# A change to a kernel

A Trainium2 kernel in raw Bass. Each change is traced through the code before it is run; then its result is given, and at the end why.

## The inputs

From the reference program:

~~~python
kernel_name = 'mk_xattn_ffn_d1_seqx_r8_f024b9'
~~~

The reference program's inputs, by name, type and shape:

~~~text
x: float32 [8, 256, 256]
ctx_512: float32 [8, 64, 64]
L0_xattn_Wq: float32 [256, 256]
L0_xattn_Wkv_expand: float32 [512, 64]
L0_xattn_Wout: float32 [256, 256]
L0_ffn_w1: float32 [1024, 256]
L0_ffn_g1: float32 [256]
L0_ffn_w2: float32 [1024, 256]
L0_ffn_g2: float32 [256]
L0_ffn_w3: float32 [256, 1024]
L0_ffn_g3: float32 [1024]
~~~

## The kernel

This version passes the check below. Parts that the changes do not touch are left out, as marked.

~~~python
import concourse.bass as bass
from concourse import mybir
from contextlib import ExitStack
fp32 = mybir.dt.float32
bf16 = mybir.dt.bfloat16
i16 = mybir.dt.int16
ALU = mybir.AluOpType
ACT = mybir.ActivationFunctionType
AX = mybir.AxisListType
P = 128
ROUND = 1.5 * 2.0 ** 23
INT_BIAS = 0x4080
MASKED = -1.0e36
CLIP = 1e-4
def need(engine, semaphore, value):
    if isinstance(value, int) and value <= 0:
        return
    engine.wait_ge(semaphore, value)
def build_program(nc, x_d, xT_d, ctxT_d, wqT_d, wkvT_d, woutT_d, w1T_d, g1_d, w2T_d, g2_d, w3T_d, g3_d, out_d):
    B, S, D = x_d.shape
    L, _, _, SK = ctxT_d.shape
    H = g3_d.shape[0]
    NH = 16
    HD = D // NH
    TB = S // P
    DC = D // P
    HC = H // P
    HPC = NH // DC
    PR = HPC // 2
    BD = TB * D
    NT = B * TB
    WN = H * D // P
    BLK = WN // P
    stack = ExitStack()
    with stack:
        def sb(name, shape, dt=fp32):
            return stack.enter_context(nc.sbuf_tensor(name, shape, dt))
        def bank(name, columns=512):
            return stack.enter_context(nc.psum_tensor(name, [P, columns], fp32))
        def sem(name):
            return stack.enter_context(nc.semaphore(name))
# ... lines 42 to 69 left out
        probs = sb("probs", [P, TB, NH * SK])
# ... lines 71 to 101 left out
        scores_done, max_ready, shifted, probs_ready, sums_ready, recip_ready = map(sem, (
            "scores_done", "max_ready", "shifted", "probs_ready", "sums_ready", "recip_ready"))
        recip_wide, half_of_set, half_ready = sem("recip_wide"), sem("half_of_set"), sem("half_ready")
        pT_done, pT_ready, pv_done, rT_done, rT_ready, attnT_ready = map(sem, (
            "pT_done", "pT_ready", "pv_done", "rT_done", "rT_ready", "attnT_ready"))
# ... lines 107 to 111 left out
        AHEAD = 6
        def from_(b, first):
            return not isinstance(b, int) or b >= first
        def late(b):
            return isinstance(b, int) and AHEAD <= b < B
        def live(b):
            return not isinstance(b, int) or b < B
# ... lines 119 to 160 left out
        up1_done, up2_done, gate_ready, hh_ready, sq_ready, c_ready, cm_ready = map(sem, (
            "up1_done", "up2_done", "gate_ready", "hh_ready", "sq_ready", "c_ready", "cm_ready"))
        bound_ready, w_down_ready, ms_ready, r_ready, mh_ready, rmh_ready, qsh_ready, dqh_ready = map(sem, (
            "bound_ready", "w_down_ready", "ms_ready", "r_ready", "mh_ready", "rmh_ready", "qsh_ready", "dqh_ready"))
        qh_ready, hT_done, hT_ready, down_done, y_ready = map(sem, (
            "qh_ready", "hT_done", "hT_ready", "down_done", "y_ready"))
        stored = (sem("stored_even"), sem("stored_odd"))
        last_c_ready = sem("last_c_ready")
        def low_half(ap):
            return ap.bitcast(bf16).rearrange("p (n two) -> p n two", two=2)[:, :, 0]
        def schedule(engine, slot):
            for T in range(1, 3 * TB):
                slot(T, T % TB, T // TB)
            with engine.Fori(3, B - 2) as j:
                for t in range(TB):
                    slot(TB * j + t, t, j)
            for T in range(NT - 2 * TB, NT + 3):
                slot(T, T % TB, T // TB)
        def live_tile(T):
            return not isinstance(T, int) or 0 <= T < NT
        def last_tile(T):
            return isinstance(T, int) and T == NT - 1
        def tile_cols(b, t, n=D):
            return bass.ds(b * BD + t * D, n)
        with nc.Block() as block:
            @block.sync
            def _(sp):
                def load_x(b0, n):
                    return sp.dma_start(
                        x_sb[:, b0 * BD:(b0 + n) * BD].rearrange("p (n d) -> p n d", d=D),
                        x_d[b0:b0 + n].rearrange("b (t p) d -> p (b t) d", p=P))
                def load_xT(b0, n):
                    return sp.dma_start(xT[:, b0:b0 + n, :, :], xT_d[:, b0:b0 + n, :, :])
# ... lines 194 to 196 left out
                def load_w(i, w):
                    sp.dma_start(w_in[:, i * WN:(i + 1) * WN], w).then_inc(w_ld[i], 16)
# ... lines 199 to 208 left out
                def store(T, t):
                    need(sp, y_ready, T + 1)
                    sp.dma_start(out_d.rearrange("b s d -> (b s) d")[bass.ds(T * P, P), :],
                                 y[:, t, :]).then_inc(stored[t], 16)
# ... lines 213 to 218 left out
            def _(pool):
# ... lines 220 to 241 left out
                                base=SK - 1, pattern=[[0, 1]], channel_multiplier=-1)
                g.affine_select(out=key_half[:, 1:2], in_=key_half[:, 1:2], compare_op=ALU.is_ge, fill=0.0,
                                base=-SK, pattern=[[0, 1]], channel_multiplier=1)
                pool.wait_ge(ones_set, 5)
                g.affine_select(out=head_of[:], in_=head_of[:], compare_op=ALU.is_ge, fill=0.0, base=HD - 1,
                                pattern=[[HD, HPC]], channel_multiplier=-1).then_inc(const_set, 1)
                def row_scales(wave, b, n):
                    cols = slice(b * TB, (b + n) * TB)
                    pool.wait_ge(stats_done, b + n)
                    g.tensor_tensor(out=ln_ve[:, cols], in0=ln_mv[:, cols, 1], in1=ln_eps[:, cols],
                                    op=ALU.add).then_inc(ve_done, 1)
                    pool.wait_ge(ve_done, wave)
                    g.tensor_tensor(out=ln_rstd[:, cols], in0=ln_ve[:, cols], in1=neg_half[:, cols],
                                    op=ALU.pow).then_inc(rstd_done, 1)
                def keys(b):
                    need(pool, scores_done, b)
                    g.tensor_tensor(
                        out=k_pair[:], in0=kT[:, :, bass.ds(b * SK, SK)].unsqueeze(2).to_broadcast([P, DC, 2, SK]),
                        in1=half_of[:].unsqueeze(1).unsqueeze(3).to_broadcast([P, DC, 2, SK]),
                        op=ALU.mult).then_inc(kp_ready, 1)
                def values(b):
                    need(pool, pv_done, b)
                    v = v_all[:].rearrange("p b d -> p (b d)")[:, bass.ds(b * D, D)]
                    g.tensor_tensor(
                        out=v_pair[:], in0=v.rearrange("p (n h d) -> p n h d", h=2, d=HD),
                        in1=key_half[:].unsqueeze(1).unsqueeze(3).to_broadcast([P, 2 * PR, 2, HD]),
                        op=ALU.mult).then_inc(vp_ready, 1)
                pool.wait_ge(const_set, 3)
                row_scales(1, 0, 1)
                pool.wait_ge(kT_set, 2)
                pool.wait_ge(half_of_set, 1)
                keys(0)
                row_scales(2, 1, 2)
                keys(1)
                pool.wait_ge(v_set, 1)
                values(0)
                ath_step = [0]
                def step(instruction):
                    ath_step[0] += 1
                    instruction.then_inc(ath_steps, 1)
                    pool.wait_ge(ath_steps, ath_step[0])
                sq, poly, log, diff = (w_tmp[:, n, :] for n in range(4))
                def arctanh_terms():
                    pool.wait_ge(ws_ready, 1)
                    step(g.tensor_scalar(w_ln[:, 0, :], w_s[:], 1.0, None, ALU.add))
                    g.tensor_scalar(w_ln[:, 1, :], w_s[:], -1.0, 1.0, ALU.mult, ALU.add).then_inc(ln_in, 1)
                    step(g.tensor_tensor(out=sq, in0=w_s[:], in1=w_s[:], op=ALU.mult))
                    step(g.tensor_scalar(poly, sq, 2.0 / 13, 2.0 / 11, ALU.mult, ALU.add))
                    for n in (9, 7, 5, 3, 1):
                        step(g.tensor_tensor(out=poly, in0=poly, in1=sq, op=ALU.mult))
                        step(g.tensor_scalar(poly, poly, 2.0 / n, None, ALU.add))
                    step(g.tensor_tensor(out=poly, in0=poly, in1=w_s[:], op=ALU.mult))
                def log_branch():
                    pool.wait_ge(ln_out, 1)
                    pool.wait_ge(small_ready, 1)
                    step(g.tensor_tensor(out=log, in0=w_ln[:, 0, :], in1=w_ln[:, 1, :], op=ALU.subtract))
                    step(g.tensor_tensor(out=diff, in0=poly, in1=log, op=ALU.subtract))
                    step(g.tensor_tensor(out=diff, in0=diff, in1=w_small[:], op=ALU.mult))
                    step(g.tensor_tensor(out=diff, in0=log, in1=diff, op=ALU.add))
                    g.tensor_scalar(w_ath[:], diff, 0.5 / 127, None, ALU.mult).then_inc(ath_ready, 1)
                    pool.wait_ge(ath_ready, 1)
                    g.tensor_scalar(w_down[:], w_ath[:, 2:3], CLIP / 127, None, ALU.mult).then_inc(w_down_ready, 1)
                def half_sums(b):
                    need(pool, sums_ready, b)
                    for t in range(TB):
                        need(pool, probs_ready, 2 * b + t + 1)
                        e = probs[:, t, :].rearrange("p (n h k) -> p n h k", h=2, k=SK // 2)
                        last = g.tensor_tensor(out=half_sum[:, t, :, :], in0=e[:, :, 0, :], in1=e[:, :, 1, :],
                                               op=ALU.add)
                    last.then_inc(half_ready, 1)
                def factor(b):
                    need(pool, b_stats, b + 1)
                    g.tensor_tensor(out=fb_ve[:], in0=fb_mv[:, :, 1], in1=one_eps[:], op=ALU.mult).then_inc(b_ve, 1)
                    need(pool, b_ve, 2 * b + 1)
                    g.tensor_tensor(out=fb_ve[:], in0=fb_ve[:], in1=eps_eps[:], op=ALU.add).then_inc(b_ve, 1)
                    need(pool, b_ve, 2 * b + 2)
                    g.tensor_tensor(out=fb_a[:, bass.ds(b * TB, TB)], in0=fb_ve[:], in1=neg_half[:, 0:TB],
                                    op=ALU.pow).then_inc(b_a, 1)
                    need(pool, b_a, b + 1)
                    g.tensor_tensor(out=fb_bound[:], in0=fb_a[:, bass.ds(b * TB, TB)], in1=over_clip[:],
                                    op=ALU.mult).then_inc(fbb_ready, 1)
                def token_scale(b):
                    need(pool, rmx_ready, b + 1)
                    need(pool, fbb_ready, b + 1)
                    need(pool, qx_ready, 2 * b)
                    for t in range(TB):
                        last = g.tensor_scalar(qs_x[:, t, :], rm_x[:, t, :], 127.0, fb_bound[:, t:t + 1], ALU.mult, ALU.min)
                    last.then_inc(qsx_ready, 1)
                def scaled(b):
                    need(pool, xc_ready, b + 1)
                    need(pool, qx_ready, 2 * b)
                    for t in range(TB):
                        last = g.tensor_tensor(out=u[:, t, :, :],
                                               in0=xc[:, t, :].unsqueeze(1).to_broadcast([P, 2, D]),
                                               in1=g12[:], op=ALU.mult)
                    last.then_inc(u_ready, 1)
                def iteration(j):
                    if from_(j, 3):
                        token_scale(j - 3)
                    if from_(j, 1):
                        values(j)
                    if from_(j, 2):
                        factor(j - 2)
                    if live(j + 2):
                        keys(j + 2)
                    if from_(j, 2):
                        scaled(j - 2)
                    if live(j + 1):
                        half_sums(j + 1)
                def gained(T, t):
                    need(pool, hh_ready, T + 1)
                    g.tensor_tensor(out=c_h[:, t, :], in0=hh[:, t, :], in1=g3b[:], op=ALU.mult).then_inc(c_ready, 1)
                def scales(T, t, b):
                    now, before = slice(t, t + 1), slice(1 - t, 2 - t)
                    if live_tile(T - 1):
                        need(pool, cm_ready, T)
                        need(pool, bound_ready, T)
                    if live_tile(T):
                        need(pool, sq_ready, T + 1)
                        g.tensor_tensor(out=ms_h[:, now], in0=sum_sq[:, now], in1=rms_eps[:],
                                        op=ALU.add).then_inc(ms_ready, 1)
                    if live_tile(T - 1):
                        g.tensor_scalar(m_h[:, before], c_max[:, before], bound_h[:, before], 127.0, ALU.mult,
                                        ALU.max).then_inc(mh_ready, 1)
                    if live_tile(T):
                        need(pool, ms_ready, T + 1)
                        g.tensor_tensor(out=r_h[:, now], in0=ms_h[:, now], in1=neg_half[:, 0:1],
                                        op=ALU.pow).then_inc(r_ready, 1)
                    if live_tile(T - 1):
                        need(pool, mh_ready, T)
                        need(pool, y_ready, T - 2)
                        g.tensor_tensor(out=dq_h[:, before], in0=m_h[:, before], in1=w_down[:],
                                        op=ALU.mult).then_inc(dqh_ready, 1)
                    if live_tile(T):
                        need(pool, r_ready, T + 1)
                        need(pool, boundx_ready, b + 1)
                        g.tensor_tensor(out=bound_h[:, now], in0=r_h[:, now], in1=bound_x[:, bass.ds(2 * T + 1, 1)],
                                        op=ALU.mult).then_inc(bound_ready, 1)
                def slot(T, t, b):
                    if live_tile(T) and not last_tile(T):
                        gained(T, t)
                    if t == 0 and late(b + AHEAD):
                        factor(b + AHEAD)
                        scaled(b + AHEAD)
                    scales(T, t, b)
                    if t == 1 and late(b + AHEAD):
                        token_scale(b + AHEAD)
                half_sums(0)
                row_scales(3, 3, 2)
                iteration(0)
                row_scales(4, 5, B - 5)
                pool.wait_ge(v_set, 4)
                pool.wait_ge(g_ld, 48)
                iteration(1)
                arctanh_terms()
                iteration(2)
                iteration(3)
                log_branch()
                for j in range(4, B - 1):
                    iteration(j)
                token_scale(4)
                values(7)
                factor(5)
                scaled(5)
                token_scale(5)
                slot(0, 0, 0)
                schedule(pool, slot)
            @block.tensor
            def _(pe):
                def transpose(out, in_, n=P):
                    return nc.tensor.matmul(out, in_, ident[0:n, 0:n], is_transpose=True, start=True, stop=True)
                pe.wait_ge(ident_set, 1)
                def values_of(b, bank_):
                    for n in range(2):
                        last = nc.tensor.matmul(bank_[:, n * D:(n + 1) * D], ctxT[:, b + n, :, :],
                                                wkvT[:, D:2 * D], start=True, stop=True)
                    last.then_inc(v_done, 1)
                def query(b):
                    need(pe, rT_ready, b - 2)
                    for oc in range(DC):
                        for kc in range(DC):
                            last = nc.tensor.matmul(bank5[:, oc * S:(oc + 1) * S], wqT[:, kc, oc * P:(oc + 1) * P],
                                                    xT[:].rearrange("p b c s -> p (b c s)")[:, bass.ds((b * DC + kc) * S, S)], start=(kc == 0), stop=(kc == DC - 1))
                    last.then_inc(q_done, 1)
                def scores(b):
                    need(pe, shifted, 2 * b)
                    for r in range(PR):
                        nc.tensor.matmul(wide[:, r * 512:r * 512 + 2 * P], ident_h[:], mask_h[:],
                                         start=True, stop=True)
                    need(pe, qT_ready, b + 1)
                    need(pe, kp_ready, b + 1)
                    for t in range(TB):
                        for c in range(DC):
                            for r in range(PR):
                                rows, at = slice(32 * r, 32 * r + 32), r * 512 + (t * DC + c) * P
                                last = nc.tensor.matmul(wide[:, at:at + P], qT[rows, c, t * P:(t + 1) * P],
                                                        k_pair[rows, c, :, :], start=(t == 1), stop=True,
                                                        skip_group_check=True)
                    last.then_inc(scores_done, 1)
                def probs_T(b, t):
                    need(pe, probs_ready, 2 * b + t + 1)
                    for g in range(2):
                        need(pe, pT_ready, 4 * b + 2 * t + g - 1)
                        for i in range(PR):
                            n = g * PR + i
                            last = transpose(halves[g][:, i * P:(i + 1) * P], probs[:, t, n * P:(n + 1) * P])
                        last.then_inc(pT_done, 1)
                def weigh(b):
                    need(pe, pT_ready, 4 * b + 4)
                    need(pe, vp_ready, b + 1)
                    need(pe, bank4_free, b)
                    for c in range(DC):
                        for r in range(PR):
                            last = nc.tensor.matmul(bank4[32 * r:32 * r + 32, c * S:(c + 1) * S],
                                                    v_pair[:, c * PR + r, :, :], probsT[:, c * PR + r, :],
                                                    start=True, stop=True)
                    last.then_inc(pv_done, 1)
                def recip_T(b):
                    need(pe, recip_wide, b + 1)
                    if live(b + 2):
                        need(pe, qT_ready, b + 3)
                    for c in range(DC):
                        for t in range(TB):
                            last = transpose(bank5[:, c * S + t * P:c * S + (t + 1) * P], recip_w[:, t, c * P:(c + 1) * P])
                    last.then_inc(rT_done, 1)
                def project(b):
                    need(pe, attnT_ready, b + 1)
                    for t in range(TB):
                        for c in range(DC):
                            last = nc.tensor.matmul(bank4[:, t * D:(t + 1) * D], attnT[:, c, t * P:(t + 1) * P],
                                                    woutT[:, c, :], start=(c == 0), stop=(c == DC - 1))
                    last.then_inc(wo_done, 1)
                def keep_warm(n):
                    for _ in range(n):
                        nc.tensor.matmul(wide[:, 1536:1536 + P], ones[:], ones[:], start=True, stop=True)
                pe.wait_ge(const_set, 1)
                keep_warm(8)
                pe.wait_ge(wq_ld, 16)
                for kc in range(DC):
                    last = nc.tensor.matmul(bank7[:, 0:D], ones[:], wqT[:, kc, :], start=(kc == 0), stop=(kc == DC - 1))
                last.then_inc(wq_summed, 1)
                pe.wait_ge(ctx_ld, 16)
                pe.wait_ge(wkv_ld, 16)
                for c in range(DC):
                    last = nc.tensor.matmul(wide[:, (2 + c) * 512:(3 + c) * 512], wkvT[:, c * P:(c + 1) * P],
                                            ctxT[:, :, 0, :], start=True, stop=True)
                last.then_inc(kT_done, 1)
                pe.wait_ge(xT0_in, 16)
                pe.wait_ge(wq_centred, 1)
                query(0)
                pe.wait_ge(kT_set, 2)
                pe.wait_ge(cast_set, 1)
                pe.wait_ge(const_set, 3)
                scores(0)
                pe.wait_ge(xT12_in, 16)
                query(1)
                values_of(0, bank4)
                values_of(2, bank7)
                pe.wait_ge(v_set, 1)
                values_of(4, bank4)
                def transposed(bank_, q, n):
                    return nc.tensor.matmul(bank_[:].bitcast(bf16)[:, n * P:(n + 1) * P], low_half(q), ident_h[:],
                                            is_transpose=True, start=True, stop=True)
                def tokens_T(b, bank_):
                    need(pe, xqT_ready, b)
                    for t in range(TB):
                        need(pe, qx_ready, 2 * b + t + 1)
                        for w in range(2):
                            for c in range(DC):
                                last = transposed(bank_, q_x[:, t, w, c * P:(c + 1) * P], (t * 2 + w) * DC + c)
                    last.then_inc(xT_done, 1)
                def weight_sum():
                    need(pe, rT_ready, 1)
                    pe.wait_ge(abs_done, 3)
                    nc.tensor.matmul(bank5[:, 0:3], ones[:], abs_sum[:], start=True, stop=True).then_inc(wsum_done, 1)
                def iteration(j):
                    if live(j + 1):
                        scores(j + 1)
                    if j == 0:
                        pe.wait_ge(v_set, 2)
                    probs_T(j, 0)
                    if j == 0:
                        values_of(6, bank5)
                    if from_(j, 3):
                        need(pe, rT_ready, j)
                        tokens_T(j - 3, bank5)
                    if from_(j, 1):
                        project(j - 1)
                    probs_T(j, 1)
                    if j == 0:
                        pe.wait_ge(v_set, 4)
                    if j == 1:
                        weight_sum()
                        pe.wait_ge(ws_ready, 1)
                    if from_(j, 3):
                        need(pe, xqT_ready, j - 2)
                    if live(j + 2):
                        query(j + 2)
                    weigh(j)
                    recip_T(j)
                iteration(0)
                pe.wait_ge(wout_ld, 16)
                pe.wait_ge(xT_in, 16)
                iteration(1)
                for j in range(2, B - 1):
                    iteration(j)
                pe.wait_ge(tern_ready, 3)
                def xqT_cols(T, n):
                    return xqT[:].rearrange("p t n k -> p (t n k)")[:, bass.ds((T * 2 * DC + n) * P, P)]
                def up(T, t, b, w):
                    if w == 0:
                        need(pe, xqT_ready, b + 1)
                        need(pe, gate_ready, T)
                    else:
                        need(pe, hh_ready, T)
                    w_cols = wT[:, w * WN:(w + 1) * WN].rearrange("p (c h) -> p c h", c=DC)
                    for n in range(H // 512):
                        for c in range(DC):
                            last = nc.tensor.matmul(wide[:, (w * 2 + n) * 512:(w * 2 + n + 1) * 512],
                                                    xqT_cols(T, w * DC + c), w_cols[:, c, n * 512:(n + 1) * 512],
                                                    start=(c == 0), stop=(c == DC - 1))
                    last.then_inc((up1_done, up2_done)[w], 1)
                def hidden_T(T, t):
                    need(pe, qh_ready, T + 1)
                    need(pe, hT_ready, T - 1)
                    for n in range(HC):
                        last = transposed(hT_banks[t], q_h[:, t, n * P:(n + 1) * P], n)
                    last.then_inc(hT_done, 1)
                def down(T, t):
                    need(pe, hT_ready, T + 1)
                    if isinstance(T, int) and T in (1, 3):
                        pe.wait_ge(xqT_ready, AHEAD + 1 + T // 2)
                    need(pe, y_ready, T - 1)
                    w_cols = wT[:, 2 * WN:3 * WN].rearrange("p (n d) -> p n d", d=D)
                    for n in range(HC):
                        last = nc.tensor.matmul(down_banks[t][:, 0:D], hT[:, t, n, :], w_cols[:, n, :],
                                                start=(n == 0), stop=(n == HC - 1))
                    last.then_inc(down_done, 1)
                def slot(T, t, b):
                    if live_tile(T + 1):
                        up(T + 1, 1 - t, b + t, 1)
                    if live_tile(T + 2):
                        up(T + 2, t, b + 1, 0)
                    if live_tile(T - 2):
                        down(T - 2, t)
                    if live_tile(T - 1):
                        hidden_T(T - 1, 1 - t)
                    if t == 0 and late(b + AHEAD - 1) and b > 0:
                        need(pe, y_ready, 2 * (b - 1))
                        tokens_T(b + AHEAD - 1, bank7)
# ... lines 592 to 609 left out
                def query_copy(b):
                    need(act, q_done, b + 1)
                    need(act, scores_done, b)
                    a.copy(qT[:].rearrange("p c s -> p (c s)"), bank5[:]).then_inc(qT_ready, 1)
                def probs_T_copy(b, t):
                    for g in range(2):
                        need(act, pT_done, 4 * b + 2 * t + g + 1)
                        a.copy(probsT[:, g * PR:(g + 1) * PR, t * P:(t + 1) * P],
                               halves[g][:].rearrange("p (n s) -> p n s", s=P)).then_inc(pT_ready, 1)
                def recip_widen(b):
                    need(act, recip_ready, b + 1)
                    a.copy(recip_w[:].rearrange("p t (n d) -> p (t n) d", d=HD),
                           recip[:].rearrange("p t n -> p (t n)").unsqueeze(2).to_broadcast(
                               [P, TB * NH, HD])).then_inc(recip_wide, 1)
                def recip_T_copy(b):
                    need(act, rT_done, b + 1)
                    a.copy(recipT[:].rearrange("p c s -> p (c s)"), bank5[:]).then_inc(rT_ready, 1)
                def exponentials(b, t):
                    need(act, shifted, 2 * b + t + 1)
                    a.activation(probs[:, t, :], probs[:, t, :], ACT.Exp,
                                 scale=ln_rstd[:, bass.ds(2 * b + t, 1)]).then_inc(probs_ready, 1)
                def abs_sums(i):
                    a.activation(wT[:, bass.ds(i * WN, WN)], w_in[:, bass.ds(i * WN, WN)], ACT.Abs,
                                 accum_out=abs_sum[:, bass.ds(i, 1)]).then_inc(abs_done, 1)
                def weight_sums(i):
                    act.wait_ge(w_ld[i], 16)
                    abs_sums(i)
                def weight_tanh(i):
                    a.activation(w_in[:, bass.ds(i * WN, WN)], w_in[:, bass.ds(i * WN, WN)], ACT.Tanh,
                                 scale=w_inv[:, bass.ds(i, 1)]).then_inc(tanh_ready, 1)
# ... lines 640 to 643 left out
                def values_copy(b, bank_):
                    act.wait_ge(v_done, b // 2 + 1)
                    a.copy(v_all[:, b:b + 2, :].rearrange("p b d -> p (b d)"), bank_[:]).then_inc(v_set, 1)
# ... lines 647 to 655 left out
                def quantise(b):
                    need(act, u_ready, b + 1)
                    need(act, qsx_ready, b + 1)
                    need(act, xT_done, b)
                    for t in range(TB):
                        for w in range(2):
                            last = a.activation(q_x[:, t, w, :], u[:, t, w, :], ACT.Identity,
                                                scale=qs_x[:, t, w:w + 1], bias=round_c[:, 0:1])
                        last.then_inc(qx_ready, 1)
                def tokens_T_copy(b, bank_):
                    need(act, xT_done, b + 1)
                    n = TB * 2 * DC * P
                    a.activation(xqT[:].rearrange("p t n k -> p (t n k)")[:, bass.ds(b * n, n)], bank_[:].bitcast(i16),
                                 ACT.Identity, bias=round_c[:, 1:2]).then_inc(xqT_ready, 1)
                def iteration(j):
                    if from_(j, 2):
                        recip_T_copy(j - 1)
                    if from_(j, 3):
                        quantise(j - 3)
                    recip_widen(j)
                    probs_T_copy(j, 0)
                    if from_(j, 3):
                        tokens_T_copy(j - 3, bank5)
                    if live(j + 1):
                        exponentials(j + 1, 0)
                    probs_T_copy(j, 1)
                    if live(j + 1):
                        exponentials(j + 1, 1)
                    if live(j + 2):
                        query_copy(j + 2)
# ... lines 686 to 695 left out
                recip_T_copy(0)
                weight_sums(2)
                iteration(1)
                act.wait_ge(inv_ready, 1)
                weight_tanh(0)
                act.wait_ge(rstd_done, 4)
                iteration(2)
                weight_tanh(1)
                act.wait_ge(ln_in, 1)
                a.activation(w_ln[:], w_ln[:], ACT.Ln).then_inc(ln_out, 1)
                iteration(3)
                weight_tanh(2)
                for j in range(4, 6):
                    iteration(j)
                def silu(T, t, b):
                    need(act, up1_done, T + 1)
                    need(act, dqx_ready, b + 1)
                    a.activation(gate[:, t, :], wide[:, 0:H], ACT.Silu,
                                 scale=dq_x[:, bass.ds(2 * T, 1)]).then_inc(gate_ready, 1)
                def square(T, t, b):
                    need(act, hh_ready, T + 1)
                    need(act, rootx_ready, b + 1)
                    a.activation(sq_junk[:, t, :], hh[:, t, :], ACT.Square, scale=root_x[:, bass.ds(2 * T + 1, 1)],
                                 accum_out=sum_sq[:, t:t + 1]).then_inc(sq_ready, 1)
                def hidden_T_copy(T, t):
                    need(act, hT_done, T + 1)
                    a.activation(hT[:, t, :, :].rearrange("p n k -> p (n k)"), hT_banks[t][:].bitcast(i16), ACT.Identity,
                                 bias=round_c[:, 1:2]).then_inc(hT_ready, 1)
                def slot(T, t, b):
                    if live_tile(T + 1):
                        silu(T + 1, 1 - t, b + t)
                    if live_tile(T):
                        square(T, t, b)
                    if t == 0 and late(b + AHEAD - 1) and b > 0:
                        quantise(b + AHEAD - 1)
                    if t == 1 and late(b + AHEAD - 1) and b > 0:
                        tokens_T_copy(b + AHEAD - 1, bank7)
                    if live_tile(T - 2):
                        hidden_T_copy(T - 2, t)
                recip_T_copy(5)
                quantise(3)
                recip_widen(6)
                probs_T_copy(6, 0)
                tokens_T_copy(3, bank5)
                probs_T_copy(6, 1)
                exponentials(7, 0)
                recip_T_copy(6)
                exponentials(7, 1)
                silu(0, 0, 0)
                probs_T_copy(7, 0)
                probs_T_copy(7, 1)
                quantise(4)
                recip_widen(7)
                silu(1, 1, 0)
                recip_T_copy(7)
                tokens_T_copy(4, bank7)
                square(0, 0, 0)
                quantise(5)
                tokens_T_copy(5, bank7)
                schedule(act, slot)
            @block.vector
            def _(dve):
                v = nc.vector
                def measure(b):
                    for t in range(TB):
                        v.bn_stats(ln_bn[:, TB * b + t, :], x_sb[:, tile_cols(b, t)]).then_inc(bn_done, 1)
                    need(dve, bn_done, 2 * b + 2)
                def aggregate(b):
                    for t in range(TB):
                        last = v.bn_aggr(ln_mv[:, TB * b + t, :], ln_bn[:, TB * b + t, :])
                    last.then_inc(stats_done, 1)
                def by_head(ap, t):
                    return ap[:].rearrange("p (r t n k) -> p r t n k", r=PR, t=TB, k=SK)[:, :, t, :, :]
                def by_pair(ap):
                    return ap.rearrange("p (r n) -> p r n", r=PR)
                def maximum(b, t):
                    need(dve, scores_done, b + 1)
                    v.tensor_reduce(out=by_pair(row_max[:, t, :]), in_=by_head(wide, t), op=ALU.max,
                                    axis=AX.X).then_inc(max_ready, 1)
                def shift(b, t):
                    need(dve, max_ready, 2 * b + t + 1)
                    need(dve, pT_done, 4 * b - 2 + 2 * t if not isinstance(b, int) or b else 0)
                    v.tensor_tensor(probs[:, t, :].rearrange("p (r n k) -> p r n k", r=PR, k=SK), by_head(wide, t),
                                    by_pair(row_max[:, t, :]).unsqueeze(3).to_broadcast([P, PR, 2 * DC, SK]),
                                    ALU.subtract).then_inc(shifted, 1)
                def sums(b):
                    need(dve, half_ready, b + 1)
                    v.tensor_reduce(out=row_sum[:], in_=half_sum[:], op=ALU.add, axis=AX.X).then_inc(sums_ready, 1)
                    need(dve, sums_ready, b + 1)
                    need(dve, recip_wide, b)
                    v.reciprocal(recip[:], row_sum[:]).then_inc(recip_ready, 1)
                def divide(b):
                    need(dve, pv_done, b + 1)
                    need(dve, rT_ready, b + 1)
                    v.tensor_tensor(attnT[:].rearrange("p c s -> p (c s)"), bank4[:],
                                    recipT[:].rearrange("p c s -> p (c s)"), ALU.mult).then_inc(attnT_ready, 1)
                def residual(b):
                    need(dve, wo_done, b + 1)
                    cols = bass.ds(b * BD, BD)
                    v.tensor_tensor(x_sb[:, cols], bank4[:], x_sb[:, cols], ALU.add).then_inc(bank4_free, 1)
                def ternary(i):
                    need(dve, tanh_ready, i + 1)
                    v.tensor_scalar(wT[:, i * WN:(i + 1) * WN], w_in[:, i * WN:(i + 1) * WN], ROUND, ROUND, ALU.add,
                                    ALU.subtract).then_inc(tern_ready, 1)
                dve.wait_ge(ident_set, 1)
                v.tensor_copy(ident_h[:], ident[:]).then_inc(cast_set, 1)
                dve.wait_ge(const_set, 3)
                v.tensor_reduce(out=half_of[:], in_=head_of[:].rearrange("p (r h) -> p h r", h=2), op=ALU.add,
                                axis=AX.X).then_inc(half_of_set, 1)
                dve.wait_ge(wq_summed, 1)
                v.scalar_tensor_tensor(out=wqT[:], in0=bank7[:, 0:D].unsqueeze(1).to_broadcast([P, DC, D]),
                                       scalar=-1.0 / D, in1=wqT[:], op0=ALU.mult, op1=ALU.add).then_inc(wq_centred, 1)
                dve.wait_ge(kT_done, 1)
                v.tensor_scalar(kT[:, 0, :], wide[:, 1024:1536], float(HD) ** -0.5, None, ALU.mult).then_inc(kT_set, 1)
                dve.wait_ge(x0_in, 16)
                measure(0)
                aggregate(0)
                dve.wait_ge(x12_in, 16)
                for b in (1, 2):
                    measure(b)
                    aggregate(b)
                maximum(0, 0)
                maximum(0, 1)
                shift(0, 0)
                shift(0, 1)
                def measure_sum(b):
                    for t in range(TB):
                        v.bn_stats(fb_bn[:, t, :], x_sb[:, tile_cols(b, t)]).then_inc(b_bn, 1)
                    need(dve, b_bn, 2 * b + 2)
                def aggregate_sum(b):
                    for t in range(TB):
                        last = v.bn_aggr(fb_mv[:, t, :], fb_bn[:, t, :])
                    last.then_inc(b_stats, 1)
                def centre(b):
                    need(dve, b_stats, b + 1)
                    for t in range(TB):
                        last = v.tensor_scalar(xc[:, t, :], x_sb[:, tile_cols(b, t)], fb_mv[:, t, 0:1], None,
                                               ALU.subtract)
                    last.then_inc(xc_ready, 1)
                def token_max(b):
                    need(dve, u_ready, b + 1)
                    v.tensor_reduce(out=u_max[:, bass.ds(b * 2 * TB, 2 * TB)].rearrange("p (t w) -> p t w", w=2), in_=u[:],
                                    op=ALU.max, axis=AX.X, apply_absolute_value=True).then_inc(u_max_ready, 1)
                def token_recip(b):
                    need(dve, u_max_ready, b + 1)
                    need(dve, qsx_ready, b)
                    v.reciprocal(rm_x[:].rearrange("p t w -> p (t w)"),
                                 u_max[:, bass.ds(b * 2 * TB, 2 * TB)]).then_inc(rmx_ready, 1)
                def dequant(b, n):
                    dve.wait_ge(u_max_ready, b + n)
                    dve.wait_ge(b_a, b + n)
                    tiles, cols = slice(b * TB, (b + n) * TB), slice(b * 2 * TB, (b + n) * 2 * TB)
                    v.tensor_tensor(m_x[:, tiles, :], u_max[:, cols].rearrange("p (t w) -> p t w", w=2),
                                    fb_a[:, tiles].unsqueeze(2).to_broadcast([P, n * TB, 2]), ALU.mult).then_inc(mx_ready, n)
                    dve.wait_ge(mx_ready, b + n)
                    v.scalar_tensor_tensor(out=dq_x[:, cols].rearrange("p (t w) -> p t w", w=2), in0=m_x[:, tiles, :],
                                           scalar=CLIP, in1=w_ath[:, 0:2].unsqueeze(1).to_broadcast([P, n * TB, 2]),
                                           op0=ALU.max, op1=ALU.mult).then_inc(dqx_ready, n)
                    dve.wait_ge(dqx_ready, b + n)
                    v.tensor_scalar(root_x[:, cols], dq_x[:, cols], float(H) ** -0.5, None,
                                    ALU.mult).then_inc(rootx_ready, n)
                    v.tensor_scalar(bound_x[:, cols], dq_x[:, cols], 127 / CLIP, None,
                                    ALU.mult).then_inc(boundx_ready, n)
                def iteration(j):
                    front = from_(j, 2)
                    sums(j)
                    if from_(j, 1):
                        divide(j - 1)
                    maximum(j + 1, 0)
                    maximum(j + 1, 1)
                    shift(j + 1, 0)
                    if from_(j, 1):
                        residual(j - 1)
                        need(dve, bank4_free, j)
                    shift(j + 1, 1)
                    if isinstance(j, int) and j == B - 2:
                        divide(j)
                    if from_(j, 1):
                        measure_sum(j - 1)
                    if front:
                        token_max(j - 2)
                    elif from_(j, 1):
                        need(dve, b_bn, 2)
                    if from_(j, 1):
                        aggregate_sum(j - 1)
                        centre(j - 1)
                    if front:
                        token_recip(j - 2)
                def weight_scales():
                    dve.wait_ge(wsum_done, 1)
                    v.tensor_scalar(w_s[:], bank5[:, 0:3], 1.0 / (H * D), None, ALU.mult).then_inc(ws_ready, 1)
                    dve.wait_ge(ws_ready, 1)
                    v.tensor_scalar(w_small[:], w_s[:], 0.25, None, ALU.is_lt).then_inc(small_ready, 1)
                    v.tensor_scalar(w_inv[:], w_s[:], 1e-8, None, ALU.add).then_inc(inv_step, 1)
                    dve.wait_ge(inv_step, 1)
                    v.reciprocal(w_inv[:], w_inv[:]).then_inc(inv_ready, 1)
                dve.wait_ge(x_in, 16)
                for b in (3, 4):
                    measure(b)
                    aggregate(b)
                sums(0)
                maximum(1, 0)
                maximum(1, 1)
                shift(1, 0)
                shift(1, 1)
                for b in range(5, B):
                    measure(b)
                    aggregate(b)
                iteration(1)
                weight_scales()
                iteration(2)
                ternary(0)
                iteration(3)
                ternary(1)
                iteration(4)
                ternary(2)
                iteration(5)
                dve.wait_ge(ath_ready, 1)
                dequant(0, 4)
                iteration(6)
                def gated(T, t):
                    need(dve, gate_ready, T + 1)
                    need(dve, up2_done, T + 1)
                    v.tensor_tensor(hh[:, t, :], gate[:, t, :], wide[:, H:2 * H], ALU.mult).then_inc(hh_ready, 1)
                def gained(T, t):
                    need(dve, hh_ready, T + 1)
                    v.tensor_tensor(c_h[:, t, :], hh[:, t, :], g3b[:], ALU.mult).then_inc(last_c_ready, 1)
                def quantise_hidden(T, t):
                    need(dve, qsh_ready, T + 1)
                    need(dve, hT_done, T - 1)
                    v.tensor_scalar(q_h[:, t, :], c_h[:, t, :], qs_h[:, t:t + 1], ROUND + INT_BIAS, ALU.mult,
                                    ALU.add).then_inc(qh_ready, 1)
                def hidden_max(T, t):
                    if last_tile(T):
                        dve.wait_ge(last_c_ready, 1)
                    else:
                        need(dve, c_ready, T + 1)
                    v.tensor_reduce(out=c_max[:, t:t + 1], in_=c_h[:, t, :], op=ALU.max, axis=AX.X,
                                    apply_absolute_value=True).then_inc(cm_ready, 1)
                def hidden_recip(T, t):
                    need(dve, cm_ready, T + 1)
                    v.reciprocal(rm_h[:, t:t + 1], c_max[:, t:t + 1]).then_inc(rmh_ready, 1)
                def hidden_scale(T, t):
                    one = slice(t, t + 1)
                    need(dve, rmh_ready, T + 1)
                    need(dve, bound_ready, T + 1)
                    v.tensor_scalar(qs_h[:, one], rm_h[:, one], 127.0, bound_h[:, one], ALU.mult, ALU.min).then_inc(qsh_ready, 1)
                def finish(T, t, b):
                    need(dve, down_done, T + 1)
                    need(dve, dqh_ready, T + 1)
                    need(dve, stored[t], 16 * b)
                    v.scalar_tensor_tensor(out=y[:, t, :], in0=down_banks[t][:, 0:D], scalar=dq_h[:, t:t + 1],
                                           in1=x_sb[:, bass.ds(T * D, D)], op0=ALU.mult,
                                           op1=ALU.add).then_inc(y_ready, 1)
                def slot(T, t, b):
                    front, measured = t == 1 and late(b + AHEAD), t == 0 and late(b + AHEAD) and T > 0
                    a = b + AHEAD
                    if live_tile(T) and not (isinstance(T, int) and T == 0):
                        gated(T, t)
                    if last_tile(T):
                        gained(T, t)
                    if live_tile(T - 1):
                        hidden_max(T - 1, 1 - t)
                    if front:
                        token_max(a)
                        token_recip(a)
                    if measured:
                        measure_sum(a)
                    if live_tile(T - 3):
                        finish(T - 3, 1 - t, b - 2 + t)
                    if measured:
                        aggregate_sum(a)
                    if measured:
                        centre(a)
                    if live_tile(T - 1):
                        hidden_recip(T - 1, 1 - t)
                    if live_tile(T - 1):
                        hidden_scale(T - 1, 1 - t)
                        quantise_hidden(T - 1, 1 - t)
                    if front:
                        dequant(a, 1)
                sums(7)
                residual(6)
                dequant(4, 1)
                gated(0, 0)
                need(dve, bank4_free, 7)
                measure_sum(6)
                token_max(5)
                token_recip(5)
                divide(7)
                aggregate_sum(6)
                centre(6)
                dequant(5, 1)
                slot(0, 0, 0)
                residual(7)
                need(dve, bank4_free, 8)
                schedule(dve, slot)
def _layouts(x, ctx, wq, wkv, wout, w1, g1, w2, g2, w3, g3):
    import numpy as np
    def chunks(w):
        return w.T.reshape(w.shape[1] // P, P, w.shape[0]).transpose(1, 0, 2)
    def by_pair(w):
        return w.reshape(*w.shape[:-1], 4, 2, 32).swapaxes(-2, -3).reshape(w.shape)
    D = x.shape[2]
    wkvT = wkv.T
    return {
        "x": x,
        "xT": x.reshape(x.shape[0], x.shape[1], D // P, P).transpose(3, 0, 2, 1),
        "ctxT": np.repeat(ctx.transpose(2, 0, 1)[:, :, None, :], 2, axis=2),
        "wqT": by_pair(chunks(wq)),
        "wkvT": np.concatenate([by_pair(wkvT[:, :D]), wkvT[:, D:]], axis=1),
        "woutT": chunks(wout),
        "w1T": chunks(w1).reshape(P, -1), "g1": g1,
        "w2T": chunks(w2).reshape(P, -1), "g2": g2,
        "w3T": chunks(w3).reshape(P, -1), "g3": g3,
    }
_INS = ["x", "ctx_512", "L0_xattn_Wq", "L0_xattn_Wkv_expand", "L0_xattn_Wout", "L0_ffn_w1", "L0_ffn_g1",
        "L0_ffn_w2", "L0_ffn_g2", "L0_ffn_w3", "L0_ffn_g3"]
def kernel(**inputs):
    import numpy as np
    import concourse.bacc as bacc
    from concourse.bass_utils import run_bass_kernel_spmd
    nc = bacc.Bacc("TRN2", target_bir_lowering=False, num_devices=1)
    arrays, args = {}, []
    for name, a in _layouts(*(np.asarray(inputs[name]) for name in _INS)).items():
        a = np.ascontiguousarray(a)
        arrays[f"in_{name}"] = a
        args.append(nc.dram_tensor(f"in_{name}", a.shape, mybir.dt.from_np(a.dtype), kind="ExternalInput").ap())
    out = nc.dram_tensor("out", inputs["x"].shape, fp32, kind="ExternalOutput").ap()
    build_program(nc, *args, out)
    r = run_bass_kernel_spmd(nc, [arrays], core_ids=[0])
    return r.results[0]["out"]
~~~

## The check

Each version is built for the chip and then run in the instruction-level simulator with its race detector on. The run must end, and the outputs must be finite and agree with the reference within bounds. A version can fail by a data race, a semaphore race, a deadlock, NaN or inf, wrong values, a read of memory that it has not written, or a refusal by the build. The simulator fills memory that was never written with NaN and refuses most reads of bytes that still belong to an earlier tile. The race detector takes semaphore waits and drains, with what follows from them, as order. Queue order serves between TensorE's matmuls and transposes, except in the row-tile case below; on another engine it does not order a compute instruction's write after an earlier compute instruction's read, whatever the distance. It also counts as data races, when nothing orders them, two engines on one PSUM bank and 32-partition quadrant, reads included; two matmuls from different row tiles of one tiling mode into one bank and quadrant; and two Pool instructions in which different Q7 cores both read or both write the same 16 partitions, the cores being counted from each operand's start partition. A wait on an engine's compute instruction covers its earlier compute instructions. Most reads of SBUF or PSUM bytes last written under another tensor's name are refused, padding included.

## Change 1, to the kernel above

~~~diff
--- before.py
+++ after.py
@@ -404,6 +404,7 @@
                 factor(5)
                 scaled(5)
                 token_scale(5)
+                pool.wait_ge(w_down_ready, 1)
                 slot(0, 0, 0)
                 schedule(pool, slot)
             @block.tensor
@@ -858,11 +859,11 @@
                                     ALU.mult).then_inc(boundx_ready, n)
                 def iteration(j):
                     front = from_(j, 2)
+                    maximum(j + 1, 0)
+                    maximum(j + 1, 1)
                     sums(j)
                     if from_(j, 1):
                         divide(j - 1)
-                    maximum(j + 1, 0)
-                    maximum(j + 1, 1)
                     shift(j + 1, 0)
                     if from_(j, 1):
                         residual(j - 1)
~~~

### Trace

1. Hunk one adds `pool.wait_ge(w_down_ready, 1)` on the Pool queue between `token_scale(5)` and `slot(0, 0, 0)`. Hunk two moves both `maximum(j + 1, t)` calls ahead of `sums(j)` and `divide(j - 1)` in the Vector `iteration`. It touches `wide`, `row_max`, `max_ready`, and the position of `row_sum`, `recip`, `attnT`, `sums_ready`, `recip_ready` and `attnT_ready`.

2. Can the added wait stall? `log_branch()` runs between Pool iterations 3 and 4 and ends with the `w_down` write and `.then_inc(w_down_ready, 1)`. That producer precedes the wait on the same queue and waits only for `ath_ready`, its predecessor's increment. The value reaches 1. The consumer is `in1=w_down[:]` in `scales`, which gains a direct order.

3. Does an early `maximum` close a cycle? At j=1 it needs `scores_done` 3, so `scores(2)` at the head of PE iteration 1. That needs `shifted` 4, set before Vector iteration 1; `qT_ready` 3 from ACT iteration 0; and `kp_ready` 3 from `keys(2)` in Pool iteration 0. PE iteration 0 ends with `recip_T(0)`, fed by `sums(0)`, which stands outside the loop function and before it. No term comes from `sums(1)` or `divide(0)`.

4. At j=4, `scores(5)` needs `shifted` 10 from Vector iteration 3, `query_copy(5)` from ACT iteration 3 and `keys(5)` from Pool iteration 3. PE iteration 3 must finish: `project(2)` needs `divide(2)`, and `recip_T(3)` needs `sums(3)`, both in Vector iteration 3. `tokens_T(0)` needs `quantise(0)`, hence `token_scale(0)` and `token_recip(0)` from Vector iteration 2. All are behind the moved calls.

5. At j=6, `scores(7)` needs `shifted` 14, `qT_ready` 8 from ACT iteration 5 and `kp_ready` 8 from Pool iteration 5. Pool must have passed `log_branch`, which needs `ln_out`. ACT issues that after iteration 2 and `weight_tanh(1)`, with `ln_in` from `arctanh_terms`; `ws_ready` comes after Vector iteration 1. PE's `weight_sum` in iteration 1 follows `project(0)`, whose `divide(0)` is inside Vector iteration 1 and is reached once `scores(2)` exists. No cycle forms.

6. Is `row_max` overwritten while `shift(j, t)` reads it? `scores_done` j+2 implies `need(pe, shifted, 2 * b)` with b=j+1, thus both shifts of batch j. That also orders reading `wide` against PE writes: the next `scores` waits for the later shifts. ACT touches `wide` only in the later `silu`.

7. Is `probs` overwritten before Pool's `half_sums(j)` has read it? `shift(j + 1, 0)` writes `probs[:, 0]`. `sums(j)` still waits `half_ready` j+1 ahead of that shift, and the transposes are covered by `pT_done` 4j+2. For j=1 the values are 2 and 6. The guard remains because `sums` stays before the shift.

8. Formerly the `max_ready` wait in `shift(j + 1, 0)` also covered `sums(j)` and `divide(j - 1)`; now it does not. Does a hazard lose its order? The Trainium skill's Vector page warns that queue order alone does not make a same-engine read-after-write safe, and the check does not take it as order for a write after an earlier read either. The next `row_sum` write is in `sums(j + 1)`, against the read by reciprocal j. It waits `half_ready` j+2, whose `probs_ready` 2j+4 follows `shifted` 2j+4. That shift was issued after reciprocal j, so its completion covers it.

9. `recip` is rewritten after `recip_wide` j, whose producer follows `recip_ready` j. `attnT` is rewritten after `pv_done`: `weigh(j)` follows `project(j - 1)`, which waits `attnT_ready` j. The extra `divide(6)` waits `pv_done` 7, behind `project(5)`, which needs `attnT_ready` 6. Those orders do not pass through `max_ready`.

10. Within `sums(j)`, its reciprocal waits `sums_ready` j+1 directly. `bank4` is read by `divide(j - 1)` after `weigh(j - 1)`, and `project(j - 1)` writes it only after `attnT_ready` j. `residual(j - 1)` then waits `wo_done` j. `fb_bn` and `fb_mv` keep `bank4_free` and `b_bn` as their separators.

11. Semaphore counts and increment order per semaphore are the same: `max_ready` rises by two per trip, and the others by one, all from Vector. Operands and shapes are untouched. The riskiest altered order is the lost `max_ready` cover over reciprocal j; the `half_ready` to `shifted` chain closes it. The forecast is a pass.

Verdict before the run: it passes the check (chance of passing: 95 in 100).

### Result

The version passed the check. It also gave the right result on a Trainium2 chip.

## Why change 1 passed

A near version failed with a data race:

~~~text
RaceCondition: Single-core race (core 0)
WRITE(probs) without proper synchronization with prior op READ(probs) which is Pool instruction #37, but this WRITE is only synchronized with Pool instructions through #36.
Prior Instruction I-150 :  PL TensorTensor wait:S[probs_ready]>=3 out=[dt.float32@half_sum_set:[[1024, 128], [1, 512]]] in=[dt.float32@probs_set:[[2048, 128], [64, 16], [1, 32]], dt.float32@probs_set+32:[[2048, 128], [64, 16], [1, 32]]] op=AluOpType.add 
[cut]
~~~

From that version to this one:

~~~diff
--- before.py
+++ after.py
@@ -860,10 +860,10 @@
                 def iteration(j):
                     front = from_(j, 2)
+                    maximum(j + 1, 0)
+                    maximum(j + 1, 1)
+                    sums(j)
                     if from_(j, 1):
                         divide(j - 1)
-                    maximum(j + 1, 0)
                     shift(j + 1, 0)
-                    sums(j)
-                    maximum(j + 1, 1)
                     if from_(j, 1):
                         residual(j - 1)
~~~

The place that could most easily have broken is `probs`. Pool's `half_sums(j)` reads `probs[:, t, :]`, and Vector's `shift(j + 1, 0)` overwrites `probs[:, 0, :]`. The wait `need(dve, half_ready, b + 1)` at the head of `sums(b)` orders that write after the Pool read, and in this version `sums(j)` still precedes `shift(j + 1, 0)`.

The near version put `sums(j)` after `shift(j + 1, 0)`. Its message names a WRITE of `probs` against the `probs` read of a Pool TensorTensor that waits `probs_ready` >= 3 and writes `half_sum`. That wait is 2b+t+1 with b=1, t=0, so the read is in `half_sums(1)`. The write is likely `shift(2, 0)` in Vector iteration 1, which that version issues before `sums(1)`. Its own waits, `max_ready` 5 and `pT_done` 6, cover the reduction and the PE transposes, but not this Pool read.

The rule comes from the check and the message: a write must follow another engine's earlier read through a semaphore. The moved `maximum` calls write only `row_max` and read `wide`; `scores_done` j+2 follows `shifted` 2j+2, so both earlier shifts are done.

The trace in hindsight. Step 7 decided it: it names the `half_ready` wait ahead of the shift as the guard, and the near version's race confirms that guard. Steps 6 and 8 close other changed orders: 2 * b with b=j+1 gives `shifted` 2j+2, and `half_ready` j+2 rests on `probs_ready` 2j+4.

Three steps contain a false statement. In step 6, "ACT touches `wide` only in the later `silu`" cannot hold: `kT_set` must reach 2, Vector sets only `kT[:, 0, :]`, and Pool cannot read PSUM, so the other half of the `kT` product in `wide` is read by ACT in lines left out. That read is harmless, since `scores(0)` waits `kT_set` 2. In step 11, `attnT_ready` does not rise by one on every trip: iteration 6 issues both `divide(5)` and `divide(6)`, as it did before the change. In step 4, "All are behind the moved calls" would place those producers after the calls and so form a cycle. `divide(2)`, `sums(3)` and `token_recip(0)` stand in Vector iterations 3, 3 and 2, all issued before the moved calls of iteration 4.

The pass settles the deadlock doubts of steps 3 to 5 and the added wait of step 2.

To carry over. When reductions and shifts are reordered in a multi-engine loop, check that a wait which also guards another engine's read of a reused buffer still stands before the write that overwrites it.
